# A change to a kernel

A Trainium2 kernel in raw Bass. Each change is traced through the code before it is run; then its result is given, and at the end why.

## The inputs

The reference program's inputs, by name, type and shape:

~~~text
x: float32 [16, 100, 128]
ctx_1024: float32 [16, 1444, 128]
mask_Bx1xSxS2_bf0: bool [16, 1, 100, 1444]
L0_xattn_wq_w: float32 [128, 128]
L0_xattn_wq_b: float32 [128]
L0_xattn_wk_w: float32 [128, 128]
L0_xattn_wk_b: float32 [128]
L0_xattn_wv_w: float32 [128, 128]
L0_xattn_wv_b: float32 [128]
L0_xattn_wo_w: float32 [128, 128]
L0_xattn_wo_b: float32 [128]
L0_xattn_ln_g: float32 [128]
L0_xattn_ln_b: float32 [128]
L0_ffn_router_w: float32 [128, 8]
L0_ffn_router_b: float32 [8]
L0_ffn_w1: float32 [8, 128, 1024]
L0_ffn_w2: float32 [8, 512, 128]
~~~

## The kernel

This version passes the check below. Parts that the changes do not touch are left out, as marked.

~~~python
from contextlib import ExitStack
import concourse.bass as bass
from concourse import mybir
ALU = mybir.AluOpType
# ... lines 5 to 11 stand in the diff
P = 128
LN_EPS = 1e-5
# ... lines 14 to 25 left out
def build(nc, x, params, ctx_rows, ctx_rest, mask, w1, w2, out):
    B, S, D = out.shape
    S2 = mask.shape[2]
    E, _, F2 = w1.shape
    FF = F2 // 2
    HD = D // HEADS
    assert D == P and HD == 8 and FF % P == 0 and S2 % 4 == 0
    GB = 4
    NG = B // GB
    EARLY = 2
    FULL = S2 // P
    REST = S2 - FULL * P
    CW = D + 1
    ZW = D + E
# ... lines 40 to 46 stand in the diff
    PLACES = E * CAP
    LATE_MAX = (TOKENS - P + E * (P - 1)) // P
    LATE = E + 3
# ... lines 50 to 56 stand in the diff
    out_rows = out.rearrange("b s d -> (b s) d")
    with ExitStack() as stack:
        def sb(name, shape, dtype=F32):
            return stack.enter_context(nc.sbuf_tensor(name, shape, dtype))
        def bank(name):
            return stack.enter_context(nc.psum_tensor(name, [P, 512], F32))
        def sem(name):
            return stack.enter_context(nc.semaphore(name))
        par = sb("par", [P, params.shape[1]])
        wqT, wkT, wvT, woT, wo, bk_rows, bv_rows, bo_rows, g_rows, b_rows = (par[:, n * D:(n + 1) * D] for n in range(10))
        at = 10 * D
        rw, rb_rows = par[:, at:at + E], par[:, at + E:at + 2 * E]
        bq_col, bk_col, g_col, b_col, bo_col = (par[:, at + 2 * E + n:at + 2 * E + n + 1] for n in range(5))
        ident, head_mask = sb("ident", [P, P]), sb("head_mask", [P, D])
        mean_of = sb("mean_of", [P, P])
        before, ones = sb("before", [S, S], BF16), sb("ones", [S, P], BF16)
# ... lines 73 to 76 left out
        wo_mean, woZ = sb("wo_mean", [P, 1]), sb("woZ", [P, ZW])
        bo_mean, boC = sb("bo_mean", [S, 1]), sb("boC", [S, D])
        rwC, rg, rr = sb("rwC", [P, E]), sb("rg", [P, E]), sb("rr", [P, 2 * E])
# ... lines 80 to 87 stand in the diff
        x_var, x_rstd, x_nb, x_std = (sb(n, [S, B]) for n in ("x_var", "x_rstd", "x_nb", "x_std"))
# ... lines 89 to 95 stand in the diff
        gram, s_bk, w_bv = sb("gram", [P, GB, CW]), sb("s_bk", [P, GB, D]), sb("w_bv", [P, GB, D])
        w4 = sb("w4", [P, GB])
        u_sb, m_sb = sb("u_sb", [P, GB, D]), sb("m_sb", [P, GB, D])
        ctxT = sb("ctxT", [P, GB * S])
# ... lines 100 to 102 left out
        rows = sb("rows", [S, B, ROW])
# ... lines 104 to 131 left out
        experts_f, experts_i = sb("experts_f", [P, WORDS]), sb("experts_i", [P, WORDS + 1], I32)
        first_row_i = sb("first_row_i", [P, PT], I32)
        unfilled = sb("unfilled", [P, E + PT])
# ... lines 135 to 144 stand in the diff
        bank_u, bank_m, bank_c = bank("bank_u"), bank("bank_m"), bank("bank_c")
        bank_o = [bank("bank_o0"), bank("bank_o1")]
        bank_x = bank("bank_x")
        ps_w = bank_c[:, GB * S:GB * S + GB]
        ps_mean, ps_mean_g, ps_wz = (bank_m[:, n * E:(n + 1) * E] for n in range(3))
# ... lines 150 to 167 stand in the diff
        consts_ready, wide_ready = sem("consts_ready"), sem("wide_ready")
        mean_done, rg_ready, mean_g_done = sem("mean_done"), sem("rg_ready"), sem("mean_g_done")
        rr_ready, wz_done, woZ_ready = sem("rr_ready"), sem("wz_done"), sem("woZ_ready")
        part_done, part_kept = sem("part_done"), sem("part_kept")
        gram_done, gram_kept = sem("gram_done"), sem("gram_kept")
        s_bk_ready, w_done, w4_ready, w_bv_ready = sem("s_bk_ready"), sem("w_done"), sem("w4_ready"), sem("w_bv_ready")
        u_done, u_kept, m_done, m_kept = sem("u_done"), sem("u_kept"), sem("m_done"), sem("m_kept")
        c_done, c_kept, o_done = sem("c_done"), sem("c_kept"), sem("o_done")
        res_ready, o_kept, squared = sem("res_ready"), sem("o_kept"), sem("squared")
        r_rooted, h_counted, h_rooted = sem("r_rooted"), sem("h_counted"), sem("h_rooted")
        below_ready, th_ready, e1_ready = sem("below_ready"), sem("th_ready"), sem("e1_ready")
        mask_seen_all = sem("mask_seen_all")
        choice_ready, rank_done, place_ready = sem("choice_ready"), sem("rank_done"), sem("place_ready")
        early_placed, late_placed = sem("early_placed"), sem("late_placed")
# ... lines 182 to 190 stand in the diff
        block = stack.enter_context(nc.Block())
        TILES, TILES_MAX = E + LATE, E + LATE_MAX
        def more_tiles(engine):
            engine.wait_ge(table_ready, 1)
            all_done = engine.value_load(experts_i[0:1, WORDS:WORDS + 1], min_val=0, max_val=1)
            return engine.If(all_done < 1)
        def own(h):
            return slice(h * GB, (h + 1) * GB)
        @block.sync
        def _(sp):
            def load_ctx(b):
                if b >= RING:
                    sp.wait_ge(gram_done, b - RING + 1)
                sp.dma_start(ctx_sb[:, b % RING, :], ctx_rows[b]).then_inc(ctx_in[b % RING], 16)
            def load_mask(g):
                for n in (2 * g, 2 * g + 1):
                    if n >= 2:
# ... lines 208 to 241 stand in the diff
                sp.dma_start(slots[:, t % SLOTS, :], first).then_inc(slot_in[t % SLOTS], 16)
            sp.wait_ge(early_placed, 16 * GB * EARLY)
# ... lines 244 to 258 stand in the diff
            pool.memset(minus_half[:, :], -0.5).then_inc(half_set, 1)
            pool.memset(ident[:, :], 0.0).then_inc(pool_set, 1)
# ... lines 261 to 306 left out
            def place_rows(h, start=0, stop=GB):
                pool.wait_ge(place_ready, h + 1)
                if h == 0:
                    pool.wait_ge(blanked, 16)
                for b in range(h * GB + start, h * GB + stop):
                    pool.indirect_dma_start(out=token_rows[0:PLACES, :], in_=rows[:, b, :], in_offset=None,
                                            out_offset=bass.IndirectOffsetOnAxis(ap=place_i[:, b:b + 1], axis=0),
                                            bounds_check=last_place, oob_is_err=False,
                                            ).then_inc(early_placed if h < EARLY else late_placed, 16)
            def scatter(t):
                pool.wait_ge(out_ready, t + 1)
                pool.indirect_dma_start(out=out_rows[:, :], out_offset=bass.IndirectOffsetOnAxis(ap=token[:, t:t + 1], axis=0),
                                        in_=out_sb[:, t % OUTS, :], in_offset=None, bounds_check=last_token,
                                        oob_is_err=False).then_inc(out_written[t % OUTS], 16)
            def all_written(tiles):
                for n in range(OUTS):
# ... lines 323 to 334 stand in the diff
            place_rows(2, 2)
            root_h(3)
# ... lines 337 to 344 left out
            with more_tiles(pool):
                for t in range(TILES, TILES_MAX):
                    scatter(t)
                all_written(TILES_MAX)
        @block.scalar
# ... lines 350 to 360 stand in the diff
                act_.dma_start(of.rearrange("e (p k) n -> p e (k n)", p=P),
                               blank.unsqueeze(1).to_broadcast([P, E, BLANK * ROW])).then_inc(blanked, 16)
            def normalise_x(g):
                act_.wait_ge(x_nb_ready, g + 1)
                for b in range(g * GB, (g + 1) * GB):
                    last = act_.activation(xln[:, b, :], x_sb[:, b, :], ACT.Identity, bias=x_nb[:, b:b + 1],
                                           scale=x_rstd[:, b:b + 1])
                last.then_inc(xln_ready, 1)
            def keep_xT(g):
                act_.wait_ge(xlnT_done, g + 1)
                if g > 0:
                    act_.wait_ge(q_done, g)
                    act_.wait_ge(part_done, g)
                act_.activation(xlnT[:, :], bank_x[:, 0:GB * S], ACT.Copy).then_inc(xlnT_kept, 1)
            def keep_q(g):
                act_.wait_ge(q_done, g + 1)
                if g == 0:
                    act_.wait_ge(consts_ready, 1)
                act_.activation(qT[:, g * GB * S:(g + 1) * GB * S], bank_o[1][:, 0:GB * S], ACT.Identity,
                                bias=bq_dk[:, 0:1], scale=1.0 / DK).then_inc(q_kept, 1)
# ... lines 381 to 384 left out
            def keep_gram(h, pair):
                act_.wait_ge(gram_done, GB * h + 2 * pair + 2)
                if h > 0:
                    act_.wait_ge(u_done, h)
                    act_.wait_ge(w_done, h)
                act_.activation(gram[:, 2 * pair:2 * pair + 2, :],
                                bank_g[pair][:, 0:2 * CW].rearrange("p (j d) -> p j d", j=2), ACT.Copy).then_inc(gram_kept, 1)
            def column_sums(h, pair):
                act_.wait_ge(gram_kept, 2 * h + pair + 1)
                if h > 0:
                    act_.wait_ge(u_kept, h)
                elif pair == 0:
                    act_.wait_ge(par_in, 16)
                for j in (2 * pair, 2 * pair + 1):
                    last = act_.activation(s_bk[:, j, :], bk_rows, ACT.Identity, scale=gram[:, j, D:CW])
                last.then_inc(s_bk_ready, 1)
# ... lines 401 to 409 left out
            def keep_c(h):
                act_.wait_ge(c_done, h + 1)
                if h > 0:
                    act_.wait_ge(o_done, 2 * h)
                act_.activation(ctxT[:, :], bank_c[:, 0:GB * S], ACT.Copy).then_inc(c_kept, 1)
            def squares(h):
# ... lines 416 to 418 left out
                for j in range(GB):
                    if j == 2:
                        act_.wait_ge(res_ready, 2 * h + 2)
                    last = act_.activation(square[:, j, :], res[:, j, :], ACT.Square, accum_out=sq_sum[:, j:j + 1])
                last.then_inc(squared, 1)
            def see_mask(g):
                if g > 0:
                    act_.wait_ge(mask_seen_all, GB * g)
                for b in range(g * GB, (g + 1) * GB):
                    n = b // 2
                    if b % 2 == 0:
                        act_.wait_ge(mask_in[n % 2], 16 * (n // 2 + 1))
# ... lines 431 to 439 stand in the diff
                act_.wait_ge(th_ready, h + 1)
                act_.activation(e1[:, :, :], th[:, :, :], ACT.Identity, bias=1.0, scale=-1.0).then_inc(e1_ready, 1)
            def normalise(t):
                act_.wait_ge(slot_in[t % SLOTS], 16 * (t // SLOTS + 1))
                if t >= 2:
                    act_.wait_ge(h2T_done, t - 1)
# ... lines 446 to 567 stand in the diff
            for n in range(PACK):
                step.done(v.memset(digit[:, :, n, :], float(8 ** n)))
# ... lines 570 to 576 stand in the diff
                for b in range(g * GB, (g + 1) * GB):
                    last = v.bn_aggr(x_mv[:, b, :], x_stats[:, b, :])
                last.then_inc(x_counted, 1)
            def shift_x(g):
                v.wait_ge(x_rooted, g + 1)
                v.wait_ge(x_counted, g + 1)
                v.scalar_tensor_tensor(out=x_nb[:, own(g)], in0=x_mv[:, own(g), 0], scalar=-1.0, in1=x_rstd[:, own(g)],
                                       op0=ALU.mult, op1=ALU.mult).then_inc(x_nb_ready, 1)
# ... lines 585 to 624 left out
            def prepare(g):
                v.wait_ge(xlnT_done, g + 1)
                step.then()
                step.done(v.tensor_tensor(part_a[:, own(g), :], part_a[:, own(g), :],
                                          row_consts[:, 0:E].unsqueeze(1).to_broadcast([S, GB, E]), ALU.add))
                step.done(v.tensor_tensor(xln[:, own(g), :], xln[:, own(g), :],
# ... lines 631 to 641 stand in the diff
                if h > 0:
                    v.wait_ge(m_done, h)
                v.tensor_tensor(u_sb[:, :, :], bank_u[:, :].rearrange("p (j d) -> p j d", j=GB), s_bk[:, :, :],
                                ALU.add).then_inc(u_kept, 1)
            def take_m(h):
# ... lines 647 to 654 left out
            def take_o(h):
                if h > 0:
                    v.wait_ge(squared, h)
                for half in range(2):
# ... lines 659 to 665 stand in the diff
                step.done(v.tensor_tensor(res_g[:, :, :], res[:, :, :], g_rows[0:S].unsqueeze(1).to_broadcast([S, GB, D]),
                                          ALU.mult))
            def take_x1(h):
                v.wait_ge(r_rooted, h + 1)
                step.then()
                v.wait_ge(o_kept, 2 * h + 2)
# ... lines 672 to 732 left out
            def close_first_tiles():
                step.done(v.tensor_tensor(filled[:, :], next_free[:, :], base[:, :], ALU.subtract))
                step.done(v.tensor_scalar(closed[:, :], base[:, :], float(P), None, ALU.add))
                step.then()
                step.done(v.tensor_scalar(unfilled[:, 0:E], filled[:, :], lane[:, 0:1], None, ALU.is_le))
                step.done(v.tensor_tensor(next_free[:, :], next_free[:, :], closed[:, :], ALU.max))
                step.then()
            def late_table():
# ... lines 741 to 771 left out
                v.tensor_copy(experts_i[:, 0:WORDS], experts_f[:, :]).then_inc(table_ready, 1)
                step.done(v.tensor_scalar(row_limit[:, :], tile_row[:, :], next_free[:, 0:1], None, ALU.subtract))
                step.then()
                step.done(v.scalar_tensor_tensor(out=unfilled[:, E:E + PT], in0=moved[:, :, 1], scalar=lane[:, 0:1],
                                                 in1=row_limit[:, :], op0=ALU.subtract, op1=ALU.is_le))
                step.then()
            def name_rows(t):
# ... lines 779 to 794 stand in the diff
                    v.wait_ge(out_written[t % OUTS], 16 * (t // OUTS))
                s = t % SLOTS
                v.scalar_tensor_tensor(out=out_sb[:, t % OUTS, :], in0=ps_y, scalar=slots[:, s, GATE:GATE + 1],
                                       in1=slots[:, s, 0:D], op0=ALU.mult, op1=ALU.add).then_inc(out_ready, 1)
# ... lines 799 to 879 stand in the diff
            def stay_busy(bank_, n):
                for _ in range(n):
                    pe.matmul(bank_[:, :], idle[:, 0:P], idle[:, :], start=True, stop=True)
            def gram_of(b, start=0, stop=FULL + 1):
                pair = b // 2
                to = bank_g[pair % 2][:, (b % 2) * CW:(b % 2 + 1) * CW]
                rows_of = ctx_sb[:, b % RING, :].rearrange("p (c d) -> p c d", d=CW)
                if start == 0:
                    pe.wait_ge(ctx_in[b % RING], 16 * (b // RING + 1))
                    if b >= 4 and b % 2 == 0:
                        pe.wait_ge(gram_kept, pair - 1)
# ... lines 891 to 898 stand in the diff
                pe.wait_ge(xln_ready, g + 1)
# ... lines 900 to 903 left out
                for j in range(GB):
                    last = pe.transpose(bank_x[:, j * S:(j + 1) * S], xln[:, g * GB + j, :], ident[0:S, 0:S])
                last.then_inc(xlnT_done, 1)
            def q_of(g):
                pe.wait_ge(xlnT_kept, g + 1)
                if g == 0:
                    pe.wait_ge(par_in, 16)
                else:
                    pe.wait_ge(q_kept, g)
                pe.matmul(bank_o[1][:, 0:GB * S], wqT, xlnT[:, :], start=True, stop=True).then_inc(q_done, 1)
            def part_of(g):
# ... lines 915 to 926 left out
            def router_mean_g():
                pe.wait_ge(rg_ready, 1)
                pe.matmul(ps_mean_g, mean_of[:, :], rg[:, :], start=True, stop=True).then_inc(mean_g_done, 1)
# ... lines 930 to 947 left out
            def m_of(h):
                pe.wait_ge(u_kept, h + 1)
                if h > 0:
                    pe.wait_ge(m_kept, h)
                for j in range(GB):
                    last = pe.matmul(bank_m[:, j * D:(j + 1) * D], u_sb[:, j, :], wvT, start=True, stop=True)
                last.then_inc(m_done, 1)
            def c_of(h):
# ... lines 956 to 959 left out
                for j in range(GB):
                    b = h * GB + j
                    last = pe.matmul(bank_c[:, j * S:(j + 1) * S], m_sb[:, j, :], qT[:, b * S:(b + 1) * S],
                                     start=True, stop=True)
                last.then_inc(c_done, 1)
            def o_of(h):
                pe.wait_ge(c_kept, h + 1)
                if h == 0:
                    pe.wait_ge(woZ_ready, 1)
                    pe.wait_ge(q_kept, NG)
                    pe.wait_ge(part_kept, NG)
# ... lines 971 to 979 stand in the diff
                pe.wait_ge(choice_ready, h + 1)
# ... lines 981 to 989 left out
                for j in range(GB):
                    last = pe.matmul(ps_count, ones[:, :], choice[:, j, :], start=(j == 0), stop=(j == GB - 1))
# ... lines 992 to 1023 stand in the diff
                    pe.wait_ge(w2_in[t], 16)
                w2_of = w2_sb[:, bass.ds(expert, 1), :].rearrange("p o n -> p (o n)")
                for c in range(FC):
                    last = pe.matmul(ps_y, actT[:, t % 2, c * P:(c + 1) * P], w2_of[:, c * D:(c + 1) * D],
                                     start=(c == 0), stop=(c == FC - 1))
                last.then_inc(y_done, 1)
            pe.wait_ge(idle_set, 2)
# ... lines 1031 to 1116 stand in the diff
            def late(t):
                return t if t < E else (words[(t - E) // PACK] >> (3 * ((t - E) % PACK))) & 7
            experts = [late(t) for t in range(TILES_MAX)]
            def expert_of(t):
                return experts[t]
# ... lines 1122 to 1145 stand in the diff
    import numpy as np
# ... lines 1147 to 1150 left out
    x, ctx, mask, wq, bq, wk, bk, wv, bv, wo, bo, g, b, rw, rb, w1, w2 = (np.asarray(inputs[name]) for name in names)
    B, S2, D = ctx.shape
    E, FF, _ = w2.shape
    full = S2 // P
    rows = np.ones((B, P, full, D + 1), np.float32)
# ... lines 1156 to 1167 stand in the diff
    for name, a in laid.items():
        a = np.ascontiguousarray(a)
        arrays[name] = a
        args.append(nc.dram_tensor(name, a.shape, mybir.dt.from_np(a.dtype), kind="ExternalInput").ap())
# ... lines 1172 to 1174 left out
~~~

## The check

Each version is built for the chip and then run in the instruction-level simulator with its race detector on. The run must end, and the outputs must be finite and agree with the reference within bounds. A version can fail by a data race, a semaphore race, a deadlock, NaN or inf, wrong values, a read of memory that it has not written, or a refusal by the build. The simulator fills memory that was never written with NaN and refuses most reads of bytes that still belong to an earlier tile.

## Change 1, to the kernel above

~~~diff
--- before.py
+++ after.py
@@ -5,7 +5,6 @@
 ACT = mybir.ActivationFunctionType
 AX = mybir.AxisListType.X
 F32 = mybir.dt.float32
-F32R = mybir.dt.float32r
 BF16 = mybir.dt.bfloat16
 I32 = mybir.dt.int32
 U8 = mybir.dt.uint8
@@ -40,7 +39,7 @@
     TOKENS = B * S
     FC = FF // P
     MW = S2 // 4
-    RING = 5
+    RING = 8
     RSTD, NMR, GATE, TOKEN = D, D + 1, D + 2, D + 3
     ROW = D + 4
     CAP = P + (TOKENS + P - 1) // P * P
@@ -50,7 +49,8 @@
     PACK = 8
     WORDS = (LATE_MAX + PACK - 1) // PACK
     PT = WORDS * PACK
-    SLOTS, OUTS = 8, 4
+    SLOTS, OUTS = 8, 8
+    AHEAD = 5
     BLANK = 3
     assert E <= 8 and LATE < LATE_MAX
     token_rows = nc.dram_tensor("token_rows", (PLACES + LATE_MAX * P, ROW), F32, kind="Internal").ap()
@@ -80,8 +80,7 @@
         row_consts = sb("row_consts", [S, 2 * E])
         first_w = sb("first_w", [S, GB, E])
         minus_half = sb("minus_half", [S, GB])
-        w1_raw = sb("w1_raw", [P, 2, F2])
-        w1_high, w1_low = sb("w1_high", [P, E * F2], F32R), sb("w1_low", [P, E * F2], F32R)
+        w1_sb = sb("w1_sb", [P, E, F2])
         w2_sb = sb("w2_sb", [P, E, FC * D])
         x_sb, xln = sb("x_sb", [S, B, D]), sb("xln", [S, B, D])
         x_stats, x_mv = sb("x_stats", [S, B, 6]), sb("x_mv", [S, B, 2])
@@ -89,7 +88,7 @@
         xlnT, qT = sb("xlnT", [P, GB * S]), sb("qT", [P, B * S])
         part_a, part_b = sb("part_a", [S, B, E]), sb("part_b", [S, B, E])
         ctx_sb = sb("ctx_sb", [P, RING, FULL * CW])
-        rest_sb = sb("rest_sb", [REST, B * CW])
+        rest_sb = sb("rest_sb", [P, B * CW])
         mask_sb = sb("mask_sb", [S, 2, 2 * S2], U8)
         mask_seen = sb("mask_seen", [S, GB, MW], U8)
         masked, nan_or_0 = sb("masked", [S, B]), sb("nan_or_0", [S, B], I32)
@@ -135,10 +134,9 @@
         token = sb("token", [P, E + PT], I32)
         slots = sb("slots", [P, SLOTS, ROW])
         h2 = sb("h2", [P, 2, D])
-        h2T_high, h2T_low = sb("h2T_high", [P, 2, P], F32R), sb("h2T_low", [P, 2, P], F32R)
-        space = ctx_sb[:, :, :].rearrange("p r n -> p (r n)")
-        gate_s, act, actT = (space[:, n * 2 * FF:(n + 1) * 2 * FF].rearrange("p (s f) -> p s f", s=2) for n in range(3))
-        out_sb = space[:, 6 * FF:6 * FF + OUTS * D].rearrange("p (s d) -> p s d", s=OUTS)
+        h2T = sb("h2T", [P, 2, P])
+        gate_s, actT = sb("gate_s", [P, 2, FF]), sb("actT", [P, 2, FF])
+        out_sb = sb("out_sb", [P, OUTS, D])
         unused = sb("unused", [S, 1])
         blank = slots[:, 0:BLANK, :].rearrange("p k n -> p (k n)")
         bank_g = [bank("bank_g0"), bank("bank_g1")]
@@ -150,18 +148,18 @@
         ps_rows = bank_m[0:S, 3 * E:5 * E]
         ps_part = [bank_o[0][0:S, g * GB * 2 * E:(g + 1) * GB * 2 * E] for g in range(NG)]
         ps_rank, ps_count = bank_x[0:S, 0:GB * E], bank_x[:, GB * E:GB * E + E]
-        ps_h2T, ps_y = bank_m[:, 0:P], bank_c[:, 0:D]
-        bank_actT = bank_u
-        par_in, rest_in = sem("par_in"), sem("rest_in")
-        x_in = sem("x_in")
+        last_o = [bank_u, bank_m]
+        ps_h2T, ps_y = bank_o[1][:, 0:P], bank_o[0][:, 0:D]
+        par_in = sem("par_in")
+        rest_zeroed, rest_in = sem("rest_zeroed"), [sem(f"rest_in{g}") for g in range(NG)]
+        x_in = [sem(f"x_in{g}") for g in range(NG)]
         ctx_in = [sem(f"ctx_in{s}") for s in range(RING)]
         mask_in = [sem("mask_in0"), sem("mask_in1")]
-        w1_in = [sem("w1_in0"), sem("w1_in1")]
+        w1_in = [sem(f"w1_in{e}") for e in range(E)]
         w2_in = [sem(f"w2_in{e}") for e in range(E)]
         idle_set, half_set, pool_set = sem("idle_set"), sem("half_set"), sem("pool_set")
         ident_set = sem("ident_set")
         blank_set, blanked = sem("blank_set"), sem("blanked")
-        high_kept, low_kept = sem("high_kept"), sem("low_kept")
         x_counted, x_rooted, x_nb_ready = sem("x_counted"), sem("x_rooted"), sem("x_nb_ready")
         xln_ready, xlnT_done, xlnT_kept = sem("xln_ready"), sem("xlnT_done"), sem("xlnT_kept")
         q_done, q_kept = sem("q_done"), sem("q_kept")
@@ -182,9 +180,8 @@
         first_row_ready, table_ready = sem("first_row_ready"), sem("table_ready")
         slot_in = [sem(f"slot_in{n}") for n in range(SLOTS)]
         h2_ready, h2T_done = sem("h2_ready"), sem("h2T_done")
-        h2T_high_kept, h2T_low_kept = sem("h2T_high_kept"), sem("h2T_low_kept")
+        h2T_kept = sem("h2T_kept")
         a_done, silu_done, g_done, act_ready = sem("a_done"), sem("silu_done"), sem("g_done"), sem("act_ready")
-        actT_done, actT_kept = sem("actT_done"), sem("actT_kept")
         y_done, out_ready = sem("y_done"), sem("out_ready")
         out_written = [sem(f"out_written{n}") for n in range(OUTS)]
         dve, pool_step = sem("dve_step"), sem("pool_step")
@@ -208,34 +205,48 @@
                         sp.wait_ge(mask_seen_all, 2 * (n - 1))
                     sp.dma_start(mask_sb[:, n % 2, :],
                                  mask[:, 2 * n:2 * n + 2, :].rearrange("q b k -> q (b k)")).then_inc(mask_in[n % 2], 16)
-            def load_w2(start, stop):
-                for e in range(start, stop):
-                    sp.dma_start(w2_sb[:, e, :], w2[e]).then_inc(w2_in[e], 16)
+            def load_x(g):
+                sp.dma_start(x_sb[:, own(g), :], x[g].rearrange("q (b d) -> q b d", d=D)).then_inc(x_in[g], 16)
+            def load_rest(g):
+                sp.wait_ge(rest_zeroed, g + 1)
+                sp.dma_start(rest_sb[0:REST, g * GB * CW:(g + 1) * GB * CW], ctx_rest[g]).then_inc(rest_in[g], 16)
+            def load_weights(e):
+                sp.dma_start(w1_sb[:, e, :], w1[e]).then_inc(w1_in[e], 16)
+                sp.dma_start(w2_sb[:, e, :], w2[e]).then_inc(w2_in[e], 16)
             load_ctx(0)
-            sp.dma_start(rest_sb[:, :], ctx_rest[:, :]).then_inc(rest_in, 16)
+            load_x(0)
+            load_rest(0)
             load_ctx(1)
-            for q in (slice(0, S // 16 * 16), slice(S // 16 * 16, S)):
-                sp.dma_start(x_sb[q, :, :], x[q, :, :]).then_inc(x_in, 16)
+            load_x(1)
             load_ctx(2)
             sp.dma_start(par[:, :], params[:, :]).then_inc(par_in, 16)
-            for b in range(3, 7):
+            load_ctx(3)
+            load_x(2)
+            load_x(3)
+            load_rest(1)
+            for b in range(4, RING):
                 load_ctx(b)
             load_mask(0)
-            load_ctx(7)
+            load_rest(2)
+            load_rest(3)
             load_ctx(8)
-            load_w2(0, 2)
             load_ctx(9)
+            load_ctx(10)
             load_mask(1)
-            load_ctx(10)
-            load_w2(2, 4)
+            load_weights(0)
             load_ctx(11)
+            load_weights(1)
             load_ctx(12)
-            load_w2(4, 6)
+            load_weights(2)
             load_ctx(13)
+            load_weights(3)
             load_mask(2)
             load_ctx(14)
-            load_w2(6, 8)
+            load_weights(4)
             load_ctx(15)
+            load_weights(5)
+            load_weights(6)
+            load_weights(7)
             def load_tile(t, first):
                 if t >= SLOTS:
                     sp.wait_ge(out_ready, t - SLOTS + 1)
@@ -244,15 +255,29 @@
             for e in range(E):
                 load_tile(e, token_rows[e * CAP:e * CAP + P, :])
             load_mask(3)
+            sp.wait_ge(table_ready, 1)
+            words = [sp.value_load(experts_i[0:1, w:w + 1], min_val=0, max_val=8 ** PACK - 1) for w in range(WORDS)]
+            def load_late_weights(n):
+                t = E + n
+                expert = (words[n // PACK] >> (3 * (n % PACK))) & 7
+                sp.wait_ge(g_done, t - E + 1)
+                sp.dma_start(w1_sb[:, t % E, :], w1[bass.ds(expert, 1)].rearrange("o p n -> p (o n)")).then_inc(w1_in[t % E], 16)
+            def load_late_rows(n):
+                first = sp.value_load(first_row_i[0:1, n:n + 1], min_val=0, max_val=PLACES + LATE_MAX * P - P)
+                load_tile(E + n, token_rows[bass.ds(first, P), :])
+            for n in range(AHEAD):
+                load_late_weights(n)
             sp.wait_ge(late_placed, 16 * GB * (NG - EARLY))
             sp.wait_ge(first_row_ready, 1)
-            def load_late(start, stop):
-                for n in range(start, stop):
-                    first = sp.value_load(first_row_i[0:1, n:n + 1], min_val=0, max_val=PLACES + LATE_MAX * P - P)
-                    load_tile(E + n, token_rows[bass.ds(first, P), :])
-            load_late(0, LATE)
+            for n in range(AHEAD):
+                load_late_rows(n)
+            for n in range(AHEAD, LATE):
+                load_late_weights(n)
+                load_late_rows(n)
             with more_tiles(sp):
-                load_late(LATE, LATE_MAX)
+                for n in range(LATE, LATE_MAX):
+                    load_late_weights(n)
+                    load_late_rows(n)
         @block.gpsimd
         def _(pool):
             step = Steps(pool, pool_step)
@@ -323,12 +348,11 @@
                     pool.wait_ge(out_written[n], 16 * ((tiles - n + OUTS - 1) // OUTS))
             root_r(0)
             root_h(0)
+            place_rows(0)
             root_r(1)
-            place_rows(0)
             root_h(1)
-            place_rows(1, 0, 1)
+            place_rows(1)
             root_r(2)
-            place_rows(1, 1)
             root_h(2)
             place_rows(2, 0, 2)
             root_r(3)
@@ -350,11 +374,6 @@
         def _(act_):
             act_.wait_ge(idle_set, 2)
             act_.activation(unused[:, :], idle[0:S, 0:1], ACT.Silu)
-            def load_w1(e):
-                if e >= 2:
-                    act_.wait_ge(high_kept, e - 1)
-                    act_.wait_ge(low_kept, e - 1)
-                act_.dma_start(w1_raw[:, e % 2, :], w1[e]).then_inc(w1_in[e % 2], 16)
             def blank_tiles():
                 act_.wait_ge(blank_set, 1)
                 of = token_rows[0:PLACES].rearrange("(e c) n -> e c n", e=E)[:, 0:BLANK * P, :]
@@ -431,9 +450,6 @@
                     words = mask_sb[:, n % 2, (b % 2) * S2:(b % 2 + 1) * S2].bitcast(I32)
                     act_.activation(mask_seen[:, b % GB, :], words, ACT.Copy,
                                     accum_out=masked[:, b:b + 1]).then_inc(mask_seen_all, 1)
-            def round_high(e):
-                act_.wait_ge(w1_in[e % 2], 16 * (e // 2 + 1))
-                act_.activation(w1_high[:, e * F2:(e + 1) * F2], w1_raw[:, e % 2, :], ACT.Copy).then_inc(high_kept, 1)
             def exponents(h):
                 act_.wait_ge(below_ready, h + 1)
                 act_.activation(th[:, :, :], below[:, :, :], ACT.Tanh, scale=0.5).then_inc(th_ready, 1)
@@ -446,122 +462,92 @@
                 s = t % SLOTS
                 act_.activation(h2[:, t % 2, :], slots[:, s, 0:D], ACT.Identity, bias=slots[:, s, NMR:NMR + 1],
                                 scale=slots[:, s, RSTD:RSTD + 1]).then_inc(h2_ready, 1)
-            def keep_high(t):
+            def keep_h2T(t):
                 act_.wait_ge(h2T_done, t + 1)
                 if t >= 2:
                     act_.wait_ge(g_done, t - 1)
-                act_.activation(h2T_high[:, t % 2, :], ps_h2T, ACT.Copy).then_inc(h2T_high_kept, 1)
+                act_.activation(h2T[:, t % 2, :], ps_h2T, ACT.Copy).then_inc(h2T_kept, 1)
             def silu(t):
                 act_.wait_ge(a_done, t + 1)
                 if t >= 2:
                     act_.wait_ge(act_ready, t - 1)
                 act_.activation(gate_s[:, t % 2, :], bank_g[0][:, :], ACT.Silu).then_inc(silu_done, 1)
-            def keep_actT(t):
-                act_.wait_ge(actT_done, t + 1)
-                if t >= 2:
-                    act_.wait_ge(y_done, t - 1)
-                act_.activation(actT[:, t % 2, :], bank_actT[:, :], ACT.Copy).then_inc(actT_kept, 1)
             normalise_x(0)
-            load_w1(0)
             keep_gram(0, 0)
             normalise_x(1)
-            load_w1(1)
+            keep_xT(0)
             column_sums(0, 0)
-            keep_xT(0)
             widen()
             blank_tiles()
             keep_q(0)
-            normalise_x(2)
             keep_xT(1)
             keep_gram(0, 1)
             column_sums(0, 1)
-            round_high(0)
+            normalise_x(2)
             keep_q(1)
-            normalise_x(3)
             outer(0)
             keep_xT(2)
-            round_high(1)
+            normalise_x(3)
             keep_q(2)
+            keep_xT(3)
+            keep_c(0)
+            keep_q(3)
+            squares(0)
             keep_gram(1, 0)
             column_sums(1, 0)
-            keep_xT(3)
-            keep_c(0)
-            load_w1(2)
-            keep_q(3)
             see_mask(0)
-            squares(0)
             keep_gram(1, 1)
             column_sums(1, 1)
-            outer(1)
-            load_w1(3)
-            round_high(2)
-            exponents(0)
-            keep_gram(2, 0)
-            column_sums(2, 0)
-            load_w1(4)
-            keep_c(1)
-            round_high(3)
-            squares(1)
-            see_mask(1)
-            keep_gram(2, 1)
-            column_sums(2, 1)
-            outer(2)
-            load_w1(5)
-            round_high(4)
-            exponents(1)
-            keep_gram(3, 0)
-            column_sums(3, 0)
-            load_w1(6)
-            keep_c(2)
-            round_high(5)
-            squares(2)
-            see_mask(2)
-            keep_gram(3, 1)
-            column_sums(3, 1)
+            for h in (1, 2):
+                outer(h)
+                exponents(h - 1)
+                keep_c(h)
+                squares(h)
+                keep_gram(h + 1, 0)
+                column_sums(h + 1, 0)
+                see_mask(h)
+                if h == NG - 2:
+                    normalise(0)
+                    keep_h2T(0)
+                    normalise(1)
+                keep_gram(h + 1, 1)
+                column_sums(h + 1, 1)
+            silu(0)
             outer(3)
-            load_w1(7)
-            round_high(6)
-            normalise(0)
+            keep_h2T(1)
             exponents(2)
-            normalise(1)
-            keep_high(0)
+            silu(1)
+            normalise(2)
             keep_c(3)
+            keep_h2T(2)
+            normalise(3)
             def tile(t, stop):
                 silu(t)
                 if t + 1 < stop:
-                    keep_high(t + 1)
-                if t == 1:
-                    squares(3)
-                if t > 0:
-                    keep_actT(t - 1)
+                    keep_h2T(t + 1)
                 if t + 2 < stop:
                     normalise(t + 2)
-            tile(0, TILES)
-            round_high(7)
-            tile(1, TILES)
+            squares(3)
+            tile(2, TILES)
             see_mask(3)
-            tile(2, TILES)
             tile(3, TILES)
             tile(4, TILES)
             exponents(3)
             for t in range(5, TILES):
                 tile(t, TILES)
-            keep_actT(TILES - 1)
             with more_tiles(act_):
                 normalise(TILES)
-                keep_high(TILES)
+                keep_h2T(TILES)
                 normalise(TILES + 1)
-                silu(TILES)
-                keep_high(TILES + 1)
-                normalise(TILES + 2)
-                for t in range(TILES + 1, TILES_MAX):
+                for t in range(TILES, TILES_MAX):
                     tile(t, TILES_MAX)
-                keep_actT(TILES_MAX - 1)
         @block.vector
         def _(v):
             step = Steps(v, dve)
             v.memset(idle[:, 0:256], 0.0).then_inc(idle_set, 1)
             v.memset(idle[:, 256:512], 0.0).then_inc(idle_set, 1)
+            for g in range(NG):
+                v.memset(rest_sb[:, g * GB * CW:(g + 1) * GB * CW], 0.0).then_inc(rest_zeroed, 1)
             v.memset(blank, 0.0).then_inc(blank_set, 1)
             for e in range(E):
                 step.done(v.memset(first_w[:, :, e], float(E - e)))
@@ -570,7 +556,7 @@
             def over(a, n=E):
                 return a.unsqueeze(2).to_broadcast([S, GB, n])
             def count_x(g):
-                v.wait_ge(x_in, 32)
+                v.wait_ge(x_in[g], 16)
                 for b in range(g * GB, (g + 1) * GB):
                     step.done(v.bn_stats(x_stats[:, b, :], x_sb[:, b, :]))
                 step.then()
@@ -631,11 +617,6 @@
                                           boC[:, :].unsqueeze(1).to_broadcast([S, GB, D]), ALU.add))
                 step.done(v.tensor_tensor(x_sb[:, own(g), :], x_sb[:, own(g), :],
                                           b_rows[0:S].unsqueeze(1).to_broadcast([S, GB, D]), ALU.add))
-            def keep_low_weights(e):
-                v.wait_ge(high_kept, e + 1)
-                of = slice(e * F2, (e + 1) * F2)
-                v.tensor_tensor(w1_low[:, of], w1_raw[:, e % 2, :], w1_high.bitcast(F32)[:, of],
-                                ALU.subtract).then_inc(low_kept, 1)
             def take_u(h):
                 v.wait_ge(u_done, h + 1)
                 v.wait_ge(s_bk_ready, 2 * (h + 1))
@@ -659,7 +640,8 @@
                     v.wait_ge(o_done, 2 * h + half + 1)
                     of = slice(2 * half, 2 * half + 2)
                     batches = slice(h * GB + 2 * half, h * GB + 2 * half + 2)
-                    rows_of = bank_o[half][0:S, 0:2 * ZW].rearrange("q (j n) -> q j n", j=2)
+                    bank_ = last_o[half] if h == NG - 1 else bank_o[half]
+                    rows_of = bank_[0:S, 0:2 * ZW].rearrange("q (j n) -> q j n", j=2)
                     v.tensor_tensor(res[:, of, :], rows_of[:, :, 0:D], xln[:, batches, :], ALU.add).then_inc(res_ready, 1)
                     v.tensor_tensor(z1[:, of, :], rows_of[:, :, D:ZW], part_b[:, batches, :], ALU.add).then_inc(o_kept, 1)
                 v.wait_ge(res_ready, 2 * h + 2)
@@ -779,16 +761,12 @@
                 v.wait_ge(slot_in[t % SLOTS], 16 * (t // SLOTS + 1))
                 step.done(v.scalar_tensor_tensor(out=token[:, t:t + 1], in0=unfilled[:, t:t + 1], scalar=SKIP,
                                                  in1=slots[:, t % SLOTS, TOKEN:TOKEN + 1], op0=ALU.mult, op1=ALU.max))
-            def keep_low(t):
-                v.wait_ge(h2T_high_kept, t + 1)
-                v.tensor_tensor(h2T_low[:, t % 2, :], ps_h2T, h2T_high.bitcast(F32)[:, t % 2, :],
-                                ALU.subtract).then_inc(h2T_low_kept, 1)
             def product(t):
                 v.wait_ge(silu_done, t + 1)
                 v.wait_ge(g_done, t + 1)
                 if t >= 2:
-                    v.wait_ge(actT_done, t - 1)
-                v.tensor_tensor(act[:, t % 2, :], gate_s[:, t % 2, :], bank_g[1][:, :], ALU.mult).then_inc(act_ready, 1)
+                    v.wait_ge(y_done, t - 1)
+                v.tensor_tensor(actT[:, t % 2, :], gate_s[:, t % 2, :], bank_g[1][:, :], ALU.mult).then_inc(act_ready, 1)
             def finish(t):
                 v.wait_ge(y_done, t + 1)
                 if t >= OUTS:
@@ -799,81 +777,64 @@
             take_parts(0)
             take_u(0)
             prepare(0)
-            keep_low_weights(0)
             take_parts(1)
+            take_m(0)
             v.wait_ge(pool_set, 15)
             step.done(v.tensor_copy(base[:, :], base_i[:, :]))
             step.done(v.tensor_copy(next_free[:, :], base_i[:, :]))
             step.done(v.tensor_copy(lane[:, :], lane_i[:, :]))
             step.done(v.tensor_copy(tile_no[:, :], tile_no_i[:, :]))
             step.done(v.tensor_copy(tile_row[:, :], tile_row_i[:, :]))
-            take_m(0)
             take_parts(2)
             prepare(1)
             take_parts(3)
             take_o(0)
-            keep_low_weights(1)
+            prepare(2)
             take_x1(0)
-            take_u(1)
-            keep_low_weights(2)
-            take_m(1)
-            choose(0)
-            place(0)
-            take_o(1)
-            prepare(2)
-            keep_low_weights(3)
-            take_x1(1)
-            take_u(2)
-            keep_low_weights(4)
-            take_m(2)
-            choose(1)
-            place(1)
-            close_first_tiles()
-            take_o(2)
             prepare(3)
-            keep_low_weights(5)
-            take_x1(2)
+            for h in (1, 2):
+                choose(h - 1)
+                take_u(h)
+                place(h - 1)
+                if h == EARLY:
+                    close_first_tiles()
+                take_m(h)
+                take_o(h)
+                take_x1(h)
+            choose(2)
             take_u(3)
+            product(0)
             take_m(3)
-            choose(2)
-            keep_low_weights(6)
+            place(2)
             name_rows(0)
-            keep_low(0)
-            place(2)
-            keep_low(1)
-            product(0)
+            product(1)
+            name_rows(1)
             take_o(3)
-            keep_low_weights(7)
-            def tile(t, stop):
-                if t + 1 < stop:
-                    keep_low(t + 1)
+            def tile(t):
                 name_rows(t)
                 product(t)
-                if t >= 2:
-                    finish(t - 2)
-            tile(1, TILES)
-            tile(2, TILES)
+                finish(t - 1)
+            finish(0)
+            name_rows(2)
+            product(2)
             take_x1(3)
-            tile(3, TILES)
+            finish(1)
+            tile(3)
             choose(3)
-            tile(4, TILES)
+            tile(4)
+            tile(5)
             place(3)
-            tile(5, TILES)
+            tile(6)
             late_table()
-            for t in range(6, TILES):
-                tile(t, TILES)
-            finish(TILES - 2)
+            for t in range(7, TILES):
+                tile(t)
             finish(TILES - 1)
             with more_tiles(v):
-                keep_low(TILES)
                 for t in range(TILES, TILES_MAX):
-                    if t + 1 < TILES_MAX:
-                        keep_low(t + 1)
                     name_rows(t)
                     product(t)
-                    if t >= TILES + 2:
-                        finish(t - 2)
-                finish(TILES_MAX - 2)
+                    if t > TILES:
+                        finish(t - 1)
                 finish(TILES_MAX - 1)
         @block.tensor
         def _(pe):
@@ -891,8 +852,8 @@
                 for c in range(start, min(stop, FULL)):
                     pe.matmul(to, rows_of[:, c, 0:D], rows_of[:, c, :], start=(c == 0), stop=False)
                 if stop > FULL:
-                    if b == 0:
-                        pe.wait_ge(rest_in, 16)
+                    if b % GB == 0:
+                        pe.wait_ge(rest_in[b // GB], 16)
                     pe.matmul(to, rest_sb[:, b * CW:b * CW + D], rest_sb[:, b * CW:(b + 1) * CW],
                               start=False, stop=True).then_inc(gram_done, 1)
             def xT_of(g):
@@ -971,9 +932,10 @@
                 else:
                     pe.wait_ge(o_kept, 2 * h)
                 for half in range(2):
+                    to = last_o[half] if h == NG - 1 else bank_o[half]
                     for j in range(2):
                         n = 2 * half + j
-                        last = pe.matmul(bank_o[half][0:S, j * ZW:(j + 1) * ZW], ctxT[:, n * S:(n + 1) * S], woZ[:, :],
+                        last = pe.matmul(to[0:S, j * ZW:(j + 1) * ZW], ctxT[:, n * S:(n + 1) * S], woZ[:, :],
                                          start=True, stop=True)
                     last.then_inc(o_done, 1)
             def ranks_of(h):
@@ -992,32 +954,26 @@
                 last.then_inc(rank_done, 1)
             def h2T_of(t):
                 pe.wait_ge(h2_ready, t + 1)
-                if t >= 1:
-                    pe.wait_ge(h2T_low_kept, t)
+                if t == 0:
+                    pe.wait_ge(o_kept, 2 * (NG - 1))
+                else:
+                    pe.wait_ge(h2T_kept, t)
                 pe.transpose(ps_h2T, h2[:, t % 2, :], ident[:, :]).then_inc(h2T_done, 1)
-            def up(t, part, expert):
+            def up(t, part):
                 if t >= 1:
                     pe.wait_ge(*((silu_done, t) if part == 0 else (act_ready, t)))
-                elif part == 0:
-                    pe.wait_ge(gram_kept, 2 * NG)
-                if t < E:
-                    pe.wait_ge(low_kept, t + 1)
-                of = bass.ds(expert * F2 + part * FF, FF)
-                pe.wait_ge(h2T_high_kept, t + 1)
-                pe.matmul(bank_g[part][:, :], h2T_high[:, t % 2, :], w1_high[:, of], start=True, stop=False)
-                pe.matmul(bank_g[part][:, :], h2T_high[:, t % 2, :], w1_low[:, of], start=False, stop=False)
-                pe.wait_ge(h2T_low_kept, t + 1)
-                pe.matmul(bank_g[part][:, :], h2T_low[:, t % 2, :], w1_high[:, of],
-                          start=False, stop=True).then_inc((a_done, g_done)[part], 1)
-            def actT_of(t):
+                else:
+                    pe.wait_ge(gram_kept, 2 * NG - 1 + part)
+                if part == 0:
+                    pe.wait_ge(w1_in[t % E], 16 * (t // E + 1))
+                    pe.wait_ge(h2T_kept, t + 1)
+                for c in range(FC):
+                    at = part * FF + c * P
+                    last = pe.matmul(bank_g[part][:, c * P:(c + 1) * P], w1_sb[:, t % E, at:at + P], h2T[:, t % 2, :],
+                                     start=True, stop=True)
+                last.then_inc((a_done, g_done)[part], 1)
+            def down(t, expert):
                 pe.wait_ge(act_ready, t + 1)
-                if t >= 1:
-                    pe.wait_ge(actT_kept, t)
-                for c in range(FC):
-                    last = pe.transpose(bank_actT[:, c * P:(c + 1) * P], act[:, t % 2, c * P:(c + 1) * P], ident[:, :])
-                last.then_inc(actT_done, 1)
-            def down(t, expert):
-                pe.wait_ge(actT_kept, t + 1)
                 if t >= 1:
                     pe.wait_ge(out_ready, t)
                 if t < E:
@@ -1031,86 +987,81 @@
             stay_busy(bank_c, 12)
             gram_of(0)
             gram_of(1)
-            gram_of(2)
+            xT_of(0)
+            gram_of(2, 0, 6)
             router_mean()
-            xT_of(0)
+            gram_of(2, 6)
+            q_of(0)
+            router_mean_g()
+            xT_of(1)
             gram_of(3, 0, 5)
-            router_mean_g()
-            gram_of(3, 5, 8)
-            q_of(0)
-            gram_of(3, 8)
             router_columns()
             part_of(0)
-            xT_of(1)
+            gram_of(3, 5)
+            q_of(1)
+            part_of(1)
             gram_of(4, 0, 5)
             u_of(0)
-            q_of(1)
-            gram_of(4, 5, 8)
-            part_of(1)
             xT_of(2)
-            gram_of(4, 8)
+            gram_of(4, 5, 9)
+            q_of(2)
+            part_of(2)
             m_of(0)
-            gram_of(5, 0, 6)
-            q_of(2)
-            gram_of(5, 6, 10)
+            gram_of(4, 9)
+            gram_of(5, 0, 3)
+            xT_of(3)
             c_of(0)
-            gram_of(5, 10)
-            part_of(2)
-            xT_of(3)
-            gram_of(6, 0, 4)
+            gram_of(5, 3, 7)
             q_of(3)
-            gram_of(6, 4, 6)
             part_of(3)
-            gram_of(6, 6)
             o_of(0)
+            gram_of(5, 7)
+            gram_of(6)
             gram_of(7)
-            gram_of(8, 0, 5)
-            u_of(1)
-            gram_of(8, 5)
-            m_of(1)
-            gram_of(9, 0, 9)
-            c_of(1)
-            gram_of(9, 9)
-            ranks_of(0)
-            gram_of(10, 0, 4)
-            o_of(1)
-            gram_of(10, 4)
-            gram_of(11)
-            gram_of(12, 0, 5)
-            u_of(2)
-            gram_of(12, 5)
-            m_of(2)
-            gram_of(13, 0, 9)
-            c_of(2)
-            gram_of(13, 9)
-            ranks_of(1)
-            gram_of(14, 0, 4)
-            o_of(2)
-            gram_of(14, 4)
-            gram_of(15)
+            for h in (1, 2):
+                b = GB * (h + 1)
+                gram_of(b, 0, 4)
+                u_of(h)
+                gram_of(b, 4, 8)
+                ranks_of(h - 1)
+                m_of(h)
+                gram_of(b, 8)
+                gram_of(b + 1, 0, 3)
+                c_of(h)
+                gram_of(b + 1, 3, 6)
+                o_of(h)
+                gram_of(b + 1, 6)
+                gram_of(b + 2)
+                if h == NG - 2:
+                    gram_of(b + 3, 0, 9)
+                    h2T_of(0)
+                    gram_of(b + 3, 9)
+                else:
+                    gram_of(b + 3)
+            up(0, 0)
             u_of(3)
+            up(0, 1)
+            h2T_of(1)
             m_of(3)
+            up(1, 0)
+            ranks_of(2)
+            up(1, 1)
+            h2T_of(2)
             c_of(3)
-            h2T_of(0)
-            ranks_of(2)
-            up(0, 0, 0)
-            h2T_of(1)
-            up(0, 1, 0)
+            down(0, 0)
             o_of(3)
             def tile(t, stop, expert_of):
-                up(t, 0, expert_of(t))
+                up(t, 0)
                 if t + 1 < stop:
                     h2T_of(t + 1)
-                up(t, 1, expert_of(t))
-                actT_of(t - 1)
-                if t >= 2:
-                    down(t - 2, expert_of(t - 2))
+                up(t, 1)
+                down(t - 1, expert_of(t - 1))
             def early(t):
                 return t
-            for t in range(1, 5):
+            for t in range(2, 6):
                 tile(t, E, early)
             ranks_of(3)
-            for t in range(5, E):
+            for t in range(6, E):
                 tile(t, E, early)
             pe.wait_ge(table_ready, 1)
             words = [pe.value_load(experts_i[0:1, w:w + 1], min_val=0, max_val=8 ** PACK - 1) for w in range(WORDS)]
@@ -1122,24 +1073,16 @@
             h2T_of(E)
             for t in range(E, TILES):
                 tile(t, TILES, expert_of)
-            actT_of(TILES - 1)
-            down(TILES - 2, expert_of(TILES - 2))
             down(TILES - 1, expert_of(TILES - 1))
             with more_tiles(pe):
                 h2T_of(TILES)
-                up(TILES, 0, expert_of(TILES))
-                h2T_of(TILES + 1)
-                up(TILES, 1, expert_of(TILES))
-                for t in range(TILES + 1, TILES_MAX):
-                    up(t, 0, expert_of(t))
+                for t in range(TILES, TILES_MAX):
+                    up(t, 0)
                     if t + 1 < TILES_MAX:
                         h2T_of(t + 1)
-                    up(t, 1, expert_of(t))
-                    actT_of(t - 1)
-                    if t >= TILES + 2:
-                        down(t - 2, expert_of(t - 2))
-                actT_of(TILES_MAX - 1)
-                down(TILES_MAX - 2, expert_of(TILES_MAX - 2))
+                    up(t, 1)
+                    if t > TILES:
+                        down(t - 1, expert_of(t - 1))
                 down(TILES_MAX - 1, expert_of(TILES_MAX - 1))
 def kernel(**inputs):
     import concourse.bacc as bacc
@@ -1156,12 +1099,14 @@
     rows[:, :, :, :D] = ctx[:, :full * P].reshape(B, P, full, D)
     rest = np.ones((S2 - full * P, B, D + 1), np.float32)
     rest[:, :, :D] = ctx[:, full * P:].transpose(1, 0, 2)
+    def by_fours(a):
+        return a.reshape(a.shape[0], B // 4, -1).transpose(1, 0, 2)
     def on_all(a):
         return np.broadcast_to(a, (P, a.shape[0]))
     params = np.concatenate([wq.T, wk.T, wv.T, wo.T, wo, on_all(bk), on_all(bv), on_all(bo), on_all(g), on_all(b), rw, on_all(rb),
                              np.stack([bq, bk, g, b, bo], axis=1)], axis=1)
-    laid = dict(x=x.transpose(1, 0, 2), params=params, ctx_rows=rows.reshape(B, P, -1),
-                ctx_rest=rest.reshape(rest.shape[0], -1), mask=mask[:, 0].transpose(1, 0, 2), w1=w1,
+    laid = dict(x=by_fours(x.transpose(1, 0, 2)), params=params, ctx_rows=rows.reshape(B, P, -1),
+                ctx_rest=by_fours(rest), mask=mask[:, 0].transpose(1, 0, 2), w1=w1,
                 w2=w2.reshape(E, FF // P, P, D).transpose(0, 2, 1, 3).reshape(E, P, FF // P * D))
     nc = bacc.Bacc("TRN2", target_bir_lowering=False, num_devices=1)
     arrays, args = {}, []
~~~

### Trace

1. The diff in order.
   - F32R is dropped. RING goes 5→8, OUTS 4→8, AHEAD=5 is new.
   - `w1_raw/high/low` become `w1_sb`. `rest_sb` becomes 128 partitions. `gate_s`, `actT`, `out_sb` and `h2T` are own tensors.
   - `ps_h2T` moves to `bank_o[1]`, `ps_y` to `bank_o[0]`, and the last o output to `bank_u`/`bank_m`.
   - `x_in`, `rest_in` and `w1_in` are split; `rest_zeroed` and `h2T_kept` are new.
   - SP loads are reordered and late weights are streamed. The orders on Pool, ACT, DVE and PE change.
   - `up` yields a transposed result, and `actT_of` is gone.
   - The host lays x and rest out by fours.

2. Layout. `by_fours(rest)` gives [4, REST, 4*CW], matching `rest_sb[0:REST, g*GB*CW:...]`. x gives [4, S, 4*D], split into q b d, which fits `x_sb[:, own(g), :]`. With stationary `w1_sb[:, e, at:at+P]` [D, 128] and moving `h2T` [D, token], `up` gives [f, token] per 128-column chunk. Four chunks fill the 512-column bank. `down` uses actT chunks [f, token] as stationary operand and w2 [f, D] as moving operand. Each chunk of `up` is a single `start=True, stop=True` group, so clearing the bank's bits harms no partial sum.

3. Does the 128-partition rest matmul read unwritten rows? DVE memsets all partitions of group g and increments `rest_zeroed`. SP waits g+1, then loads rows 0:REST. PE waits `rest_in[b // GB]` at b=0,4,8,12. Rows REST..127 hold zero and add nothing. Closed.

4. Ring of 8: `load_ctx(8)` waits gram_done 1 and `load_ctx(15)` waits 8; PE waits `16*(b//8+1)`. Each semaphore's second DMA follows a consumer of the first, so no two are in flight on one semaphore, which is what the Trainium skill's DMA page asks for.

5. Does `load_mask(1)` hold SP against what PE needs? It waits mask_seen_all 2, 4 from `see_mask(0)`. That follows `keep_gram(1, 0)` at gram_done 6, and ctx 0..10 are already issued. `load_mask(2)` needs 6 and 8 from `see_mask(1)`, after `keep_gram(2, 0)` at gram_done 10; ctx up to 13 is issued. `load_mask(3)` needs `see_mask(2)`, which ACT runs before `normalise(0)`. No cycle.

6. First-phase order. PE `part_of(3)` can need take_parts(2), which DVE runs after `take_m(0)`; `m_of(0)` precedes part_of(3) on PE. `xT_of(3)` needs normalise_x(3) and keep_xT(2), both before keep_xT(3) and keep_c(0) on ACT. `c_of(0)` precedes `q_of(3)`, and ACT takes keep_c(0) before keep_q(3). The orders agree. Lines 900-903, 915-926 and 930-959 are left out, with waits not visible.

7. Loop h=2. DVE does choose(1), take_u(2), place(1). ACT does outer(2), exponents(1). PE does u_of(2), ranks_of(1), m_of(2). u_of(2) precedes the rank wait, so outer(2) can finish and exponents(1) can serve place(1). Then place_ready reaches 2, Pool places group 1, early_placed reaches 128, and `load_tile(0)` runs. Pool's `place_rows(1)` now fully precedes root_r(2), but place(1) precedes take_x1(2) on DVE, so it does not block.

8. Banks at the switch. `h2T_of(0)` waits `o_kept` 6: DVE has read both halves of o_of(2), freeing `bank_o[1]` and also `bank_o[0]` for the later `down(0, 0)`. up(0,0) waits gram_kept 7, i.e. keep_gram(3,0), the last reader of bank_g[0]; part 1 waits 8. Could `o_of(3)` hit take_u(3) or take_m(3) in bank_u or bank_m? It waits c_kept 4. The c_of waits are left out, but m_sb for c_of(3) is take_m(3)'s output, and DVE runs take_u(3) before it. Also `ps_h2T` no longer sits in bank_m.

9. Crossing of the last attention group and first tiles. ACT: silu(0), outer(3), keep_h2T(1), exponents(2), silu(1), normalise(2), keep_c(3). PE: up(0,0), u_of(3), up(0,1), h2T_of(1), m_of(3), up(1,0), ranks_of(2), up(1,1), h2T_of(2), c_of(3). DVE: choose(2), take_u(3), product(0), take_m(3), place(2).
   - exponents(2) follows keep_h2T(1), whose h2T_done 2 is reached without DVE progress here; it needs below_ready 3 from choose(2) and serves place(2).
   - up(1,1) needs act_ready 1, from product(0) after g_done 1.
   - h2T_of(2) needs h2_ready 3, from normalise(2), before keep_c(3).
   - o_of(3), after down(0,0), then feeds take_o(3) and squares(3).

10. Middle trips. DVE runs tile(3) before choose(3), and exponents(3) follows ACT tile(4). silu(4) needs a_done 5; PE's up(4,0) needs silu_done 4, w1_in[4] 16 and h2T_kept 5, the last from keep_h2T(4) in ACT tile(3). keep_h2T(5) needs h2T_of(5), issued before up(4,1), which waits act_ready 4 from product(3), already done. ranks_of(3) follows down(4), needing out_ready 4 from finish(3) in DVE tile(4). Then place(3) at rank_done 4 is free. No deadlock.

11. Double buffers. keep_h2T(t) waits g_done t-1, silu(t) waits act_ready t-1, product(t) waits y_done t-1, normalise(t) waits h2T_done t-1. Each is the last reader of buffer t-2. PE guards single banks by `h2T_kept` t, silu_done t, act_ready t and out_ready t, so reads and writes of one PSUM bank never overlap. The Trainium skill's PSUM page demands this guard per bank.

12. Late weights. n=0: t=8, slot 0, waits g_done 1; PE then waits w1_in[0] 32. n=8: t=16, waits g_done 9, wanted 48. The last main n is 10 (g_done 11). SP's first wait, table_ready, comes after DVE tile(6), which needs only early weights. Rows(7) needs out_ready 8, from down(7) in PE tile(8), which needs rows of tiles 8 and 9, issued as n=0,1. In the conditional block n≥11 waits on main-tile counts already reachable. `experts_i` is written before table_ready; the 3-bit index stays within eight experts, and the rearrange merges a size-1 axis.

13. `out_sb`: finish(t) with t≥8 waits `16 * (t // 8)` on its own slot, and scatter waits out_ready. Slot reload waits out_ready t-7, after name_rows and finish have read it. DVE-to-DVE dependencies: prepare begins with step.then, and close_first_tiles still directly follows place(1). choose and place bodies are left out, but the order of their shared values, choose(h) and place(h) before take_o(h+1), is kept.

14. Space: 8 KiB raw plus 64 KiB split weights become 32 KiB. Three ring slots and about 13 KiB of separate tensors give back only part of what is saved. Eight PSUM banks remain, and the named semaphores stay below the 256 on the core, of which some are reserved.

15. No failure is found. The riskiest new access is the streamed write of `w1_sb[:, t % E, :]`, closed by `sp.wait_ge(g_done, t - E + 1)`. Next is o_of(3) into bank_u and bank_m, closed through c_kept 4. The remaining risk lies in left-out waits under the new orders. The forecast is a pass.

Verdict before the run: it passes the check (chance of passing: 82 in 100).

### Result

The version passed the check. It also gave the right result on a Trainium2 chip.

## Why change 1 passed

A near version deadlocked:

~~~text
DeadlockException: Deadlock detected!
simulate(): machine quiescent with 14 timeline(s) still parked — deadlock:
  Core 0: ACT waits for PE, PE waits for ACT.
  The program has branches, so an instruction said to be still to come may never run.
  Core 0: ACT is stuck at I-894 (EventSemaphore, just before kernel.py:409): gram_done (Sem160) is 5 and must be >= 6. PE I-2206 (Matmult, kernel.py:857) would add 1, but comes 9 instructions after I-2197, where PE is stuck; 10 more instructions would add to it.
  Core 0: PE is stuck at I-2197 (EventSemaphore, just before kernel.py:938): q_k
~~~

From that version to this one:

~~~diff
--- before.py
+++ after.py
@@ -492,8 +492,8 @@
             keep_xT(3)
             keep_c(0)
+            keep_q(3)
+            squares(0)
             keep_gram(1, 0)
             column_sums(1, 0)
-            keep_q(3)
-            squares(0)
             see_mask(0)
             keep_gram(1, 1)
~~~

The easiest place to break is ACT's order around `keep_q(3)`. PE runs `q_of(3)`, `part_of(3)` and `o_of(0)`, and only then `gram_of(5, 7)`, which carries the sixth gram_done. At h == 0, `o_of` holds `pe.wait_ge(q_kept, NG)`, a wait for 4, and only `keep_q(3)` adds the fourth. ACT's `keep_gram(1, 0)` waits `GB * h + 2 * pair + 2` = 6.

In the near version `keep_gram(1, 0)` stood before `keep_q(3)`. The message shows ACT at gram_done 5, needing 6, and PE stuck at a semaphore wait whose name is cut at "q_k". That is likely the q_kept wait of `o_of(0)`: `q_of(3)` needs only 3, already given by `keep_q(2)`, and the missing gram increment comes 9 instructions later. PE waits for `keep_q(3)`, and ACT cannot reach it.

This version issues `keep_q(3)` and `squares(0)` first. `keep_q(3)` needs q_done 4, which PE gives before `o_of(0)`. Next, `squares(0)` needs results of `o_of(0)`, also ahead of `gram_of(5, 7)`. PE can then finish gram 5 and release `keep_gram(1, 0)`. The rule, from the code and the message, is that blocking waits on two in-order streams must not cross.

The trace in hindsight. The forecast was right. Step 6 came nearest: it checked `keep_c(0)` and `keep_q(3)` against PE's order, but wrote "The orders agree" without pairing the gram_done 6 of `keep_gram(1, 0)` with the q_kept 4 of `o_of(0)`. Step 5 had that 6 but used it only for the masks. Step 6 is wrong in one detail: it calls lines 930-959 left out, but `m_of` is printed among them. Steps 6, 7, 8, 9, 10 and 13 rest partly on left-out bodies, and step 14's space total is an estimate. Step 12's remark on n≥11 follows from the 19 main tiles up to n=18, which is the last n: with S = 100, LATE_MAX is 19. The pass settles the build's space and the order of the unconditional part; whether the conditional tiles ran is not shown.

To carry over. When gram, q and o work is reordered on PE and ACT, pair each blocking wait on ACT with the PE instruction that meets it, and check that no earlier PE wait needs an ACT instruction placed after that blocking wait.
